# A change to a kernel

A Trainium2 kernel in raw Bass. Each change is traced through the code before it is run; then its result is given, and at the end why.

## The inputs

From the reference program:

~~~python
kernel_name = 'mk_xattn_seq_d2_seqx_r2_52de28'
~~~

The reference program's inputs, by name, type and shape:

~~~text
x: float32 [8, 512, 512]
ctx_1024: float32 [8, 512, 512]
fside_Bx1xSxS2_0: float32 [8, 1, 512, 512]
mask_Bx1x1xS2_ik0: int32 [8, 1, 1, 512]
mask_1x1xSxS_ik0: int32 [1, 1, 512, 512]
L0_xattn_w_q: float32 [512, 1024]
L0_xattn_w_k: float32 [512, 1024]
L0_xattn_w_v: float32 [512, 1024]
L0_xattn_w_o: float32 [1024, 512]
L0_xattn_ln_g: float32 [512]
L0_xattn_ln_b: float32 [512]
L1_xattn_sa_wq: float32 [512, 512]
L1_xattn_sa_bq: float32 [512]
L1_xattn_sa_wk: float32 [512, 512]
L1_xattn_sa_bk: float32 [512]
L1_xattn_sa_wv: float32 [512, 512]
L1_xattn_sa_bv: float32 [512]
L1_xattn_sa_wo: float32 [512, 512]
L1_xattn_sa_bo: float32 [512]
L1_xattn_ca_wq: float32 [512, 512]
L1_xattn_ca_bq: float32 [512]
L1_xattn_ca_wk: float32 [512, 512]
L1_xattn_ca_bk: float32 [512]
L1_xattn_ca_wv: float32 [512, 512]
L1_xattn_ca_bv: float32 [512]
L1_xattn_ca_wo: float32 [512, 512]
L1_xattn_ca_bo: float32 [512]
L1_xattn_ff_w1: float32 [2048, 512]
L1_xattn_ff_b1: float32 [2048]
L1_xattn_ff_w2: float32 [512, 2048]
L1_xattn_ff_b2: float32 [512]
L1_xattn_ln1_g: float32 [512]
L1_xattn_ln1_b: float32 [512]
L1_xattn_ln2_g: float32 [512]
L1_xattn_ln2_b: float32 [512]
L1_xattn_ln3_g: float32 [512]
L1_xattn_ln3_b: float32 [512]
~~~

## The kernel

This version passes the check below. Parts that the changes do not touch are left out, as marked.

~~~python
from contextlib import ExitStack, contextmanager
B, S, D, FF = 8, 512, 512, 2048
P = 128
NT = S // P
KT = D // P
NF = FF // P
AD = 512
NG = AD // P
COL = {"SA": 0, "CA": 12, "FF": 24, "ZERO": 40}
NCOL = 40
CONSTS = 4
ROW = {"L0": 0, "SA": 1, "CA": 2, "FF": 3}
class Stage:
    def __init__(self, name, dk, block, src, res, dst, context, bias, norm, eps, rows, cols):
        self.name, self.dk, self.block = name, dk, block
        self.src, self.res, self.dst = src, res, dst
        self.context, self.bias, self.norm, self.eps = context, bias, norm, eps
        self.rows, self.cols = rows, cols
        self.heads = AD // dk
        self.per_group = P // dk
        self.steps = self.heads * NT
        self.scale = float(dk) ** -0.5
STAGES = [
    Stage("L0a", 64, 0, "x", "x", "half", True, "side", False, 0.0, None, "ZERO"),
    Stage("L0b", 64, 4, "x", "half", "x1", True, "side", True, 1e-6, "L0", "ZERO"),
    Stage("SA", 32, 8, "x1", "x1", "x2", False, "mask", True, 1e-5, "SA", "SA"),
    Stage("CA", 32, 12, "x2", "x2", "x3", True, None, True, 1e-5, "CA", "CA"),
# ... lines 28 to 40 stand in the diff
    "SIDE",
    "MAX",
    "PV",
    "HEAD_LO",
    "X_HI",
    "GROUP_HI",
    "GROUP_LO",
# ... lines 48 to 51 left out
    "RES",
    "STATS",
    "VAR",
    "NORM",
# ... lines 56 to 61 stand in the diff
def timetable(st):
    T, NH = st.steps, st.heads
    wide = st.dk == 64
    ev = []
    def add(slot, step, what=0):
        ev.append((slot, step, what))
    def job(name, slots, later=0):
        for part, slot in enumerate(slots):
            add(slot, "JOB", (name, part))
        if name[0] != "OUT":
            add(slots[-1] + 1 + later, "J_HI", name)
            add(slots[-1] + 2 + later, "J_LO", name)
    for s in range(T):
# ... lines 75 to 92 stand in the diff
    span = T // NG
    for g in range(NG):
        at = span * (g - 1) + (0 if wide else 8)
        job(("Q", g), [at, at, at + 1, at + 1])
        k_at = at + (1 if wide else 2)
        job(("K", g), [k_at, k_at, k_at + 1, k_at + 1])
    if wide:
# ... lines 100 to 108 left out
    for tt in range(NT):
# ... lines 110 to 119 left out
        step = 1 if wide else 2
# ... lines 121 to 136 left out
    return sorted(ev, key=lambda e: (e[0], STEPS.index(e[1])))
def body_steps(st, prev, nxt):
    T = st.steps
    ev = []
    for slot, step, what in timetable(st):
# ... lines 142 to 149 left out
class Tally:
    def __init__(self, sem, unit=1, credit=0):
        self.sem, self.unit, self.credit = sem, unit, credit
        self.n, self.per, self.turn, self.marks = 0, 0, None, {}
    def next(self):
        self.n += 1
        return self.n - 1
    def mark(self, name):
        self.marks[name] = self.n - 1
    def marked(self, name):
        return self.marks.get(name)
    def done(self, n):
        v = self.unit * (n + 1) + self.credit
        return v if self.turn is None else self.turn * (self.per * self.unit) + v
class RingTally(Tally):
    def __init__(self, sems, unit=16, credit=0):
        Tally.__init__(self, None, unit, credit)
        self.sems = sems
    def slot(self, n):
        return n % len(self.sems)
    def sem_of(self, n):
        return self.sems[n % len(self.sems)]
    def done(self, n):
        R = len(self.sems)
        v = self.unit * (n // R + 1) + self.credit
        return v if self.turn is None else self.turn * (self.per // R * self.unit) + v
# ... lines 176 to 184 left out
        t.turn = None
        t.n += per * (count - 1)
        t.marks = {k: v + per * (count - 1) for k, v in t.marks.items()}
def build(nc, x, ctx_t, side, key_mask, pair_mask, w, rows, cols, out):
# ... lines 189 to 192 left out
    BIG = 3.0e38
# ... lines 194 to 197 left out
    with ExitStack() as stack:
        def sb(name, shape, dt=F32):
            return stack.enter_context(nc.sbuf_tensor(name, shape, dt))
        def sem(name):
            return stack.enter_context(nc.semaphore(name))
        W = sb("W", [P, 8, KT, D], F32R)
        R = sb("R", [P, 8, KT, D], F32R)
        cT = R[:, 0:2]
        VAL = R[:, 2:4].rearrange("p a k n -> p (a k n)").rearrange("p (k n) -> p k n", k=NT)
        PT = [R[:, 4 + 2 * i:6 + 2 * i] for i in range(2)]
        xT = sb("xT", [P, 2, KT, S], F32R)
        RAW = sb("RAW", [P, 8, D])
        xs, cs = RAW[:, 0:2], RAW[:, 2:4]
        FB = RAW[:, 4:8]
# ... lines 212 to 225 stand in the diff
        VE = sb("VE", [P, NT])
        RD = sb("RD", [P, NT])
        CONST = sb("CONST", [P, 3])
        EPS = {1e-6: 1, 1e-5: 2}
        HF = PR
        HH, HL = QK[:, :], QS.rearrange("p r c n -> p (r c) n")[:, 0:4]
        psS = stack.enter_context(nc.psum_tensor("psS", [P, 2, 512], F32))
        psT = stack.enter_context(nc.psum_tensor("psT", [P, 3, 512], F32))
        psJ = stack.enter_context(nc.psum_tensor("psJ", [P, 2, 512], F32))
        psV = stack.enter_context(nc.psum_tensor("psV", [P, 512], F32))
        xs_full = [sem(f"xs_full{i}") for i in range(2)]
        ws_full = [sem(f"ws_full{i}") for i in range(8)]
        cs_full = [sem(f"cs_full{i}") for i in range(2)]
# ... lines 239 to 246 left out
        x_hi = sem("x_hi")
        w_hi = sem("w_hi")
        w_lo = sem("w_lo")
        cs_hi = sem("cs_hi")
        cs_lo = sem("cs_lo")
        s_full = sem("s_full")
# ... lines 253 to 259 stand in the diff
        t_evac = sem("t_evac")
        pv_full = sem("pv_full")
        pv_half = sem("pv_half")
        pv_evac = sem("pv_evac")
        o_hi = sem("o_hi")
        o_lo = sem("o_lo")
        j_full = sem("j_full")
        j_hi = sem("j_hi")
        j_evac = sem("j_evac")
        mask_ready = sem("mask_ready")
        side_ready = sem("side_ready")
        res_ready = sem("res_ready")
        mv_ready = sem("mv_ready")
        var_eps = sem("var_eps")
        rstd = sem("rstd")
# ... lines 275 to 287 left out
        qs_zero = sem("qs_zero")
        def w_part(b, part):
            return (W if b < 4 else R)[:, 2 * (b % 4) + part]
        def f32(ap):
# ... lines 292 to 303 stand in the diff
            half, pair, n = name[1], name[2], st.heads // 2
            v = VAL[:, 2 * pair:2 * pair + 2].rearrange("p t (h c) -> p t h c", c=2 * st.dk)
            return v[:, :, half * n:(half + 1) * n, part * st.dk:(part + 1) * st.dk]
        def projected(st, n):
            return psJ[:, n % 2].rearrange("p (t h c) -> p t h c", t=2, c=st.dk)
# ... lines 309 to 311 left out
        def stage_loop(eng, tal, st, names, run, before_drain=lambda st: None):
            per = counts(st)
            names = names + (["cs", "cs_hi", "cs_lo"] if st.context else [])
            names = names + (["mask", "mask_ready", "side", "side_ready"] if st.bias == "side" else [])
            names = names + (["mv", "var", "rstd", "gain", "y_sum", "y_done"] if st.norm else [])
            names = names + (["res"] if st.cols != "ZERO" else [])
            run(prologue(st), 0)
            run(body_steps(st, False, True), 0)
            with turns(eng, B - 2, [(tal[k], per[k]) for k in dict.fromkeys(names) if k in tal]) as r:
                run(body_steps(st, True, True), r + 1)
            run(body_steps(st, True, False), B - 1)
            before_drain(st)
            run(drain(st), B - 1)
        block = stack.enter_context(nc.Block())
        @block.sync
        def _(sp):
            tal = dict(xs=RingTally(xs_full), x_hi=Tally(x_hi, credit=2), cs=RingTally(cs_full),
                       cs_lo=Tally(cs_lo, credit=2), ws=RingTally(ws_full), w_lo=Tally(w_lo, credit=8),
# ... lines 330 to 333 left out
            sp.dma_start(COLS[:, 0:NCOL], cols).then_inc(rows_full, 16)
            def load_x(src, b, tt):
                n = tal["x_hi"].next()
                sp.wait_ge(x_hi, tal["x_hi"].done(n - 2))
                i = tal["xs"].next()
                sp.dma_start(xs[:, tal["xs"].slot(i)], dram[src][b, tt * P:(tt + 1) * P, :]).then_inc(
                    tal["xs"].sem_of(i), 16)
            def load_w(src):
# ... lines 342 to 344 left out
                sp.dma_start(RAW[:, tal["ws"].slot(i)], src).then_inc(tal["ws"].sem_of(i), 16)
            def load_c(st, b, tt):
                n = tal["cs_lo"].next()
                sp.wait_ge(cs_lo, tal["cs_lo"].done(n - 2))
                i = tal["cs"].next()
                sp.dma_start(cs[:, tal["cs"].slot(i)], ctx_t[b, tt * P:(tt + 1) * P, :]).then_inc(
                    tal["cs"].sem_of(i), 16)
            def load_res(res, b, tt):
                i = tal["y"].next()
                sp.wait_ge(y_stored[tt], tal["y"].done(i - NT))
                sp.dma_start(Y[:, tt], dram[res][b, tt * P:(tt + 1) * P, :]).then_inc(y_full[tt], 16)
# ... lines 356 to 362 left out
            def ahead(st):
                sp.wait_ge(x_hi, tal["x_hi"].done(tal["x_hi"].n - 1))
                if st.context:
                    sp.wait_ge(cs_lo, tal["cs_lo"].done(tal["cs_lo"].n - 1))
                sp.wait_ge(s_evac, tal["s"].done(tal["s"].n - 1))
# ... lines 368 to 381 left out
            for st in STAGES:
                new_stage(tal, st)
                begin(st.rows, st.cols != "ZERO", tiles(st.block, 4))
                if st.bias == "mask":
                    for qt in range(NT):
                        i = tal["side"].next()
                        sp.dma_start(FB[:, qt].bitcast(I32), pair_mask[0, 0, qt * P:(qt + 1) * P, :]).then_inc(
                            tal["side"].sem_of(i), 16)
                def run(steps, batch):
                    for step, k, off in steps:
# ... lines 392 to 402 left out
                        elif step == "LOAD_MASK":
                            last = tal["side_ready"].marked(NT - 1)
                            if last is not None:
                                sp.wait_ge(side_ready, tal["side_ready"].done(last))
                            sp.dma_start(ROWS[:, 0].bitcast(I32), key_mask[b, 0, 0:1, :].to_broadcast([P, S])).then_inc(
                                mask_full, 16)
                        elif step == "LOAD_SIDE":
                            i = tal["side"].next()
                            last = tal["s"].marked(st.steps - NT + k)
                            if last is not None:
                                sp.wait_ge(s_evac, tal["s"].done(last))
                            sp.dma_start(FB[:, k], side[b, 0, k * P:(k + 1) * P, :]).then_inc(tal["side"].sem_of(i), 16)
# ... lines 415 to 435 left out
            with turns(sp, B - 2, [(tal[k], NT) for k in ("xs", "x_hi", "y", "y_done")]) as r:
# ... lines 437 to 441 left out
            ff_stores(B - 1)
            for tt in range(NT):
                sp.wait_ge(y_stored[tt], tal["y"].done(tal["y"].n - NT + tt))
# ... lines 445 to 451 stand in the diff
            pe.wait_ge(qs_zero, 1)
            def three(dst, a, b, first=True, last=True):
                nc.tensor.matmul(dst, a[0], b[0], start=first, stop=False)
                nc.tensor.matmul(dst, a[0], b[1], start=False, stop=False)
                return nc.tensor.matmul(dst, a[1], b[0], start=False, stop=last)
            def parts(t, kt, cols):
                return [t[:, p, kt, cols] for p in range(2)]
            def w_parts(b, kt, cols):
                return [w_part(b, p)[:, kt, cols] for p in range(2)]
            def x_turn(tt, psum=psT, ring="t", evac=t_evac, full=t_full):
                i = tal["xs"].next()
                n = tal[ring].next()
                pe.wait_ge(tal["xs"].sem_of(i), tal["xs"].done(i))
                pe.wait_ge(evac, tal[ring].done(n - 2))
                for kt in range(KT):
                    mm = nc.tensor.transpose(psum[:, n % 2, kt * P:(kt + 1) * P],
                                             xs[:, tal["xs"].slot(i), kt * P:(kt + 1) * P], ID[:, :])
                mm.then_inc(full, 1)
            def weights(count):
                for _ in range(count):
                    n = tal["w_lo"].next()
                pe.wait_ge(w_lo, tal["w_lo"].done(n))
            for st in STAGES:
                dk = st.dk
# ... lines 476 to 481 stand in the diff
                    h, qt = divmod(k, NT)
                    n = tal["s"].next()
                    if qt == 0:
                        i = tal["stack"].next()
                        pe.wait_ge(stacked, tal["stack"].done(i))
                    pe.wait_ge(s_evac, tal["s"].done(n - 2))
                    tile = slice(qt * P, (qt + 1) * P)
                    q, kk, k_lo = (QS[:, h % 2, c] for c in range(3))
                    if dk == 64:
                        nc.tensor.matmul(psS[:, n % 2], q[:, tile], kk, start=True, stop=False)
                        mm = nc.tensor.matmul(psS[:, n % 2], q[:, tile], k_lo, start=False, stop=True)
# ... lines 493 to 512 stand in the diff
                        pe.wait_ge(t_evac, tal["t"].done(tal["t"].marked(("turned", NT * h + NT - 1))))
                        pe.wait_ge(pv_evac, tal["pv"].done(n - 1))
                    if h % (st.heads // 2) == 0 and kt % 2 == 0:
                        made = tal["j"].marked(("V", h // (st.heads // 2), kt // 2))
                        pe.wait_ge(j_evac, tal["j"].done(made))
                    for p in range(2):
                        mm = nc.tensor.matmul(psV[0:2 * dk], VAL[:, kt, 2 * dk * h:2 * dk * (h + 1)],
                                              PT[h % 2][:, p, kt, :], start=(kt == 0 and p == 0),
                                              stop=(kt == NT - 1 and p == 1))
                    if kt == NT - 1:
                        mm.then_inc(pv_full, 1)
                def job(name, part):
                    if part == 0:
                        n = tal["j"].next()
                        tal["j"].mark(name)
                        if name == ("Q", 0):
                            pe.wait_ge(j_evac, tal["j"].done(tal["j"].marked(("x", NT - 1))))
                        if name == ("K", 0) and st.context:
                            pe.wait_ge(cs_lo, tal["cs_lo"].done(tal["cs_lo"].marked(NT - 1)))
                        if name == ("OUT", 0):
                            pe.wait_ge(o_lo, tal["o_lo"].done(tal["o_lo"].marked(NG - 1)))
                        pe.wait_ge(j_evac, tal["j"].done(n - 2))
                    n = tal["j"].n - 1
                    kind, last = name[0], part == KT - 1
                    if kind in "QK":
                        cols = slice(name[1] * P, (name[1] + 1) * P)
                        data, b = (xT, 0) if kind == "Q" else (src, 1)
                        mm = three(psJ[:, n % 2], w_parts(b, part, cols), parts(data, part, slice(0, S)), part == 0, last)
                    elif kind == "OUT":
                        tile = slice(name[1] * P, (name[1] + 1) * P)
                        mm = three(psJ[:, n % 2], parts(OT, part, tile), w_parts(3, part, slice(0, D)), part == 0, last)
                    else:
                        half, which = AD // 2, part // 2
                        tile = slice((2 * name[2] + which) * P, (2 * name[2] + which + 1) * P)
                        for kt in (0, 1) if part % 2 == 0 else (2, 3):
                            mm = three(psJ[:, n % 2, which * half:(which + 1) * half], parts(src, kt, tile),
                                       w_parts(2, kt, slice(name[1] * half, (name[1] + 1) * half)), kt == 0, kt == KT - 1)
                    if last:
                        mm.then_inc(j_full, 1)
                def run(steps, batch):
                    for step, k, _ in steps:
                        if step == "SCORE":
# ... lines 555 to 560 stand in the diff
                        elif step == "PV":
                            values(*k)
                        elif step == "JOB":
                            job(*k)
                        elif step == "C_LO":
                            tal["cs_lo"].next()
                            tal["cs_lo"].mark(k)
# ... lines 568 to 574 stand in the diff
            def up(f, x_last):
                n = tal["u"].next()
                if f == 0:
                    pe.wait_ge(t_evac, tal["t"].done(x_last))
                pe.wait_ge(h_full, tal["u"].done(n - 2))
                for kt in range(KT):
                    mm = three(psS[:, n % 2], w_parts(f // 4, kt, slice((f % 4) * P, (f % 4 + 1) * P)),
                               parts(xT, kt, slice(0, S)), kt == 0, kt == KT - 1)
                mm.then_inc(u_full, 1)
            def down(f):
# ... lines 585 to 590 left out
                for tt in range(NT):
                    h = [t[:, n % 4, tt * P:(tt + 1) * P] for t in (HH, HL)]
                    mm = three(acc[tt], h, w_parts(4 + f // 4, f % 4, slice(0, D)), f == 0, f == NF - 1)
                mm.then_inc(h_used, 1)
# ... lines 595 to 605 left out
            for tt in range(NT):
                x_turn(tt)
            with turns(pe, B - 1, [(tal["xs"], NT), (tal["t"], NT), (tal["u"], NF), (tal["h"], NF), (tal["acc"], NT)]):
                ff(tal["t"].n - 1, True)
# ... lines 610 to 616 stand in the diff
            act.sem_inc(h_full, 2)
            act.wait_ge(const_ready, CONSTS)
            act.wait_ge(rows_full, 16)
            def split_hi(dst, src, which, done):
                i = tal[which].next()
                act.wait_ge(tal[which].sem_of(i), tal[which].done(i))
                nc.scalar.activation(dst, src[:, tal[which].slot(i)], ACT.Copy).then_inc(done, 1)
            def x_hi_part(tt, psum=psT, ring="t", full=t_full):
                n = tal[ring].next()
                act.wait_ge(full, tal[ring].done(n))
                nc.scalar.activation(xT[:, 0, :, tt * P:(tt + 1) * P],
                                     psum[:, n % 2].rearrange("p (k t) -> p k t", k=KT), ACT.Copy).then_inc(x_hi, 1)
            for st in STAGES:
                dk = st.dk
                last = tal["j"].marked(("OUT", NT - 1))
                new_stage(tal, st)
                for b in range(4):
                    if b == 3 and last is not None:
                        act.wait_ge(j_full, tal["j"].done(last))
                    for kt in range(KT):
                        split_hi(w_part(b, 0)[:, kt], RAW, "ws", w_hi)
                def projection_hi(name):
# ... lines 639 to 642 left out
                    if kind == "Q" and used is not None:
                        act.wait_ge(stacked, tal["stack"].done(used))
                    act.wait_ge(j_full, tal["j"].done(n))
                    if kind in "QK":
                        col = bias_col(st, kind, g)
                        nc.scalar.activation(QK[:, 2 * "QK".index(kind)], psJ[:, n % 2], ACT.Identity,
                                             bias=COLS[:, col:col + 1]).then_inc(j_hi, 1)
                    else:
                        nc.scalar.activation(value_part(st, name, 0), projected(st, n), ACT.Copy).then_inc(j_hi, 1)
                def head_lo(h):
                    g, j = divmod(h, st.per_group)
                    n = tal["pv"].next()
                    act.wait_ge(pv_full, tal["pv"].done(n))
                    if j == 0:
# ... lines 657 to 682 stand in the diff
                            split_hi(cT[:, 0, k], cs, "cs", cs_hi)
                        elif step == "HEAD_LO":
                            head_lo(k)
                        elif step == "HEAD_SUM":
                            tal["pv_evac"].next()
                        elif step == "GROUP_HI":
                            group_hi(k)
                        elif step == "J_HI":
                            projection_hi(k)
                        elif step == "OUT_SUM":
                            tal["j"].next()
                            tal["j"].mark(("OUT", k))
# ... lines 695 to 701 stand in the diff
                if b == 3:
                    act.wait_ge(j_full, tal["j"].done(last))
                for kt in range(KT):
                    split_hi(w_part(b, 0)[:, kt], RAW, "ws", w_hi)
            def relu(f):
# ... lines 707 to 710 left out
                nc.scalar.activation(HF[:, n % 4], psS[:, n % 2], ACT.Relu,
                                     bias=COLS[:, COL["FF"] + f:COL["FF"] + f + 1]).then_inc(h_full, 1)
# ... lines 713 to 717 left out
                for tt in range(NT):
                    x_hi_part(tt)
            for f in range(NF):
                relu(f)
# ... lines 722 to 728 stand in the diff
                       y_sum=Tally(y_sum), mask_ready=Tally(mask_ready), mv=Tally(mv_ready), gain=Tally(y_gain))
            nc.vector.memset(CONST[:, 0:1], -0.5).then_inc(const_ready, 1)
            nc.vector.memset(CONST[:, 1:2], 1e-6).then_inc(const_ready, 1)
            nc.vector.memset(CONST[:, 2:3], 1e-5).then_inc(const_ready, 1)
            nc.vector.memset(COLS[:, NCOL:NCOL + NG], 0.0).then_inc(const_ready, 1)
            dve.sem_inc(s_evac, 2)
            dve.sem_inc(t_evac, 2)
            dve.sem_inc(pv_evac, 1)
            dve.sem_inc(j_evac, 2)
            dve.sem_inc(o_lo, 1)
            dve.sem_inc(acc_evac, NT)
            dve.sem_inc(w_lo, 8)
            dve.sem_inc(cs_lo, 2)
            dve.sem_inc(h_lo, 4)
            def gate():
                dve.sem_inc(gate_dve, 1)
            def x_lo_part(tt, psum=psT, ring="t", evac=t_evac):
                n = tal[ring].next()
                i = tal["x_hi"].next()
                dve.wait_ge(x_hi, tal["x_hi"].done(i))
                hi, lo = (xT[:, p, :, tt * P:(tt + 1) * P] for p in range(2))
                nc.vector.tensor_tensor(lo, psum[:, n % 2].rearrange("p (k t) -> p k t", k=KT), f32(hi),
                                        ALU.subtract).then_inc(evac, 1)
            def split_lo(dst, hi, src, ring, which, split, done):
                n = tal[which].next()
                dve.wait_ge(split, tal[which].done(n))
                nc.vector.tensor_tensor(dst, src[:, n % ring], f32(hi), ALU.subtract).then_inc(done, 1)
# ... lines 756 to 762 left out
            def normalise(tt):
# ... lines 764 to 767 left out
                nc.vector.scalar_tensor_tensor(out=Y[:, tt], in0=Y[:, tt], scalar=MV[:, tt, 0:1], in1=ROWS[:, 1],
                                               op0=ALU.subtract, op1=ALU.mult).then_inc(y_gain, 1)
                dve.wait_ge(rstd, tal["rstd"].done(n))
                dve.wait_ge(y_gain, tal["gain"].done(i))
                nc.vector.scalar_tensor_tensor(out=Y[:, tt], in0=Y[:, tt], scalar=RD[:, tt:tt + 1], in1=ROWS[:, 2],
                                               op0=ALU.mult, op1=ALU.add).then_inc(y_done, 1)
            rows_seen = 16
            for st in STAGES:
                dk = st.dk
# ... lines 777 to 783 left out
                if st.bias == "mask":
                    for qt in range(NT):
                        i = tal["side"].next()
                        dve.wait_ge(side_full[qt], tal["side"].done(i))
                        nc.vector.tensor_scalar(FB[:, qt], FB[:, qt].bitcast(I32), 0.0, -FILL, ALU.is_equal,
                                                ALU.mult).then_inc(conv_done, 1)
                    dve.wait_ge(conv_done, NT)
                    gate()
                def largest(k):
                    n = tal["s"].next()
                    if st.bias == "side" and k < NT:
                        i = tal["side_ready"].marked(k)
                        dve.wait_ge(side_ready, tal["side_ready"].done(i))
                    dve.wait_ge(s_full, tal["s"].done(n))
# ... lines 798 to 807 stand in the diff
                    tal["j_own"].next()
                    i = tal["j_hi"].next()
                    kind, g = name[0], name[1]
                    dve.wait_ge(j_hi, tal["j_hi"].done(i))
                    if kind in "QK":
                        col, qk = bias_col(st, kind, g), 2 * "QK".index(kind)
                        nc.vector.scalar_tensor_tensor(
                            out=QK[:, qk + 1], in0=psJ[:, n % 2], scalar=COLS[:, col:col + 1], in1=f32(QK[:, qk]),
                            op0=ALU.add, op1=ALU.subtract).then_inc(j_evac, 1)
                    else:
                        nc.vector.tensor_tensor(value_part(st, name, 1), projected(st, n), f32(value_part(st, name, 0)),
                                                ALU.subtract).then_inc(j_evac, 1)
# ... lines 820 to 828 stand in the diff
                    dve.wait_ge(o_hi, tal["o_hi"].done(i))
                    nc.vector.scalar_tensor_tensor(
                        out=OT[:, 1, g], in0=OG[:, :], scalar=COLS[:, col:col + 1], in1=f32(OT[:, 0, g]),
                        op0=ALU.add, op1=ALU.subtract).then_inc(o_lo, 1)
                def out_sum(tt):
                    n = tal["j"].next()
                    tal["j_own"].next()
                    tal["j_own"].mark(tt)
                    i = tal["y"].next()
                    dve.wait_ge(j_full, tal["j"].done(n))
                    if st.cols != "ZERO":
                        m = tal["res"].next()
                        dve.wait_ge(res_ready, tal["res"].done(m))
                    else:
                        dve.wait_ge(y_full[tt], tal["y"].done(i))
                    nc.vector.tensor_tensor(Y[:, tt], psJ[:, n % 2], Y[:, tt], ALU.add).then_inc(j_evac, 1)
                def run(steps, batch):
                    for step, k, _ in steps:
                        if step == "P_LO":
                            h, qt = divmod(k, NT)
                            n = tal["t"].next()
# ... lines 850 to 864 stand in the diff
                            tal["side_ready"].mark(k)
                            dve.wait_ge(side_full[k], tal["side"].done(i))
                            if k == 0:
                                dve.wait_ge(mask_ready, tal["mask_ready"].done(tal["mask_ready"].n - 1))
                            nc.vector.scalar_tensor_tensor(out=FB[:, k], in0=FB[:, k], scalar=1.0 / st.scale, in1=ROWS[:, 0],
                                                           op0=ALU.mult, op1=ALU.add).then_inc(side_ready, 1)
                        elif step == "MAX":
# ... lines 872 to 884 left out
                        elif step == "NORM":
                            if st.norm:
                                normalise(k)
                            else:
                                dve.wait_ge(j_evac, tal["j_own"].done(tal["j_own"].marked(k)))
                                dve.sem_inc(y_norm, 1)
                        elif step == "ROWMASK":
                            i = tal["mask"].next()
                            tal["mask_ready"].next()
# ... lines 894 to 900 stand in the diff
            for b in range(8):
                for kt in range(KT):
                    split_lo(w_part(b, 1)[:, kt], w_part(b, 0)[:, kt], RAW, 8, "w_hi", w_hi, w_lo)
            rows_seen += 48
            dve.wait_ge(rows_full, rows_seen)
            def hidden(f):
# ... lines 907 to 912 left out
                dve.wait_ge(h_hi, tal["hi"].done(m))
                nc.vector.tensor_tensor(HL[:, n % 4], HF[:, n % 4], f32(HH[:, n % 4]), ALU.subtract).then_inc(h_lo, 1)
            def sums():
                dve.wait_ge(h_used, tal["used"].done(tal["used"].n - 1))
                for tt in range(NT):
# ... lines 918 to 920 left out
                    dve.wait_ge(res_ready, tal["res"].done(m))
# ... lines 922 to 938 left out
            per = dict(x_hi=NT, t=NT, h=NF, used=NF, hi=NF, res=NT, acc_own=NT, rstd=NT, y_sum=NT, mv=NT, gain=NT)
# ... lines 940 to 943 left out
                statistics(tt)
            for tt in range(NT):
                normalise(tt)
# ... lines 947 to 957 stand in the diff
            def issued(which):
                last_op[0] = which
                tal[which].next()
            nc.gpsimd.memset(ID[:, :], 0.0).then_inc(ident_zero, 1)
            pool.wait_ge(ident_zero, 1)
            nc.gpsimd.affine_select(out=ID[:, :], in_=ID[:, :], compare_op=ALU.not_equal, fill=1.0, base=0,
# ... lines 964 to 968 left out
            def gate():
                pool.sem_inc(gate_pool, 1)
            def residual(tt):
# ... lines 972 to 975 left out
                nc.gpsimd.tensor_tensor(Y[:, tt], Y[:, tt], ROWS[:, 0], ALU.add).then_inc(res_ready, 1)
            def deviation(tt, eps):
# ... lines 978 to 985 left out
                nc.gpsimd.tensor_tensor(RD[:, tt:tt + 1], VE[:, tt:tt + 1], CONST[:, 0:1], ALU.pow).then_inc(rstd, 1)
            rows_seen = 16
            for st in STAGES:
                new_stage(tal, st)
                if st.name == "SA":
                    pool.wait_ge(s_full, tal["s"].done(tal["s"].n - 1))
# ... lines 992 to 997 left out
                def stack_piece(h, piece):
                    if piece == 0:
                        if h % st.per_group == 0:
                            split = tal["j"].marked(("K", h // st.per_group))
                            pool.wait_ge(j_evac, tal["j"].done(split))
                        used = tal["s"].marked((h - 2) % st.heads * NT + NT - 1)
                        if used is not None:
                            pool.wait_ge(s_full, tal["s"].done(used))
# ... lines 1006 to 1008 left out
                    dk, j = st.dk, h % st.per_group
                    src = f32(QK[j * dk:(j + 1) * dk])
                    dst = QS[:, h % 2]
                    pair = [src[:, 0:3:2], src[:, 1:3], src[:, 3] if dk == 64 else src[:, 0:4:3]][piece]
                    to = dst[0:dk, 2] if dk == 64 and piece == 2 else dst[piece * dk:(piece + 1) * dk, 0:2]
                    nc.gpsimd.tensor_scalar(to, pair, 1.0, 1.0, ALU.mult, ALU.mult).then_inc(stacked, 1)
                def run(steps, batch):
                    for step, k, _ in steps:
                        if step == "SCORE":
                            tal["s"].next()
                            tal["s"].mark(k)
                        elif step in ("J_LO", "X_LO", "OUT_SUM"):
                            tal["j"].next()
# ... lines 1022 to 1040 stand in the diff
            pool.wait_ge(rows_full, rows_seen)
            for tt in range(NT):
                residual(tt)
            with turns(pool, B - 1, [(tal[k], NT) for k in ("y", "mv", "var", "res", "rstd")]):
# ... lines 1045 to 1093 left out
~~~

## The check

Each version is built for the chip and then run in the instruction-level simulator with its race detector on. The run must end, and the outputs must be finite and agree with the reference within bounds. A version can fail by a data race, a semaphore race, a deadlock, NaN or inf, wrong values, a read of memory that it has not written, or a refusal by the build. The simulator fills memory that was never written with NaN and refuses most reads of bytes that still belong to an earlier tile.

## Change 1, to the kernel above

~~~diff
--- before.py
+++ after.py
@@ -28,13 +28,16 @@
 ]
 FF_BLOCK, FF_EPS = 16, 1e-5
 STEPS = [
-    "PROB",
     "P_LO",
+    "RECIP",
+    "SPREAD",
     "X_LO",
     "HEAD_SUM",
     "J_LO",
     "OUT_SUM",
+    "SCALE",
     "P_HI",
+    "PASS",
     "EXP",
     "SCORE",
     "X_TURN",
@@ -56,6 +59,7 @@
     "ROWMASK",
     "JOB",
     "TURN",
+    "R_TURN",
     "LOAD_X", "LOAD_C", "LOAD_MASK", "LOAD_SIDE", "LOAD_RES",
     "STORE",
 ]
@@ -75,18 +79,23 @@
         add(s, "SCORE", s)
         add(s, "MAX", s)
         add(s + 1, "EXP", s)
-        add(s + 2, "PROB", s)
-        add(s + 3, "TURN", s)
-        add(s + 4, "P_HI", s)
-        add(s + 5, "P_LO", s)
+        add(s + 2, "TURN", s)
+        add(s + 3, "P_HI", s)
+        add(s + 4, "P_LO", s)
     for h in range(NH):
         for kt in range(NT):
-            add(NT * h + (9, 9, 10, 10)[kt], "PV", (h, kt))
-        add(NT * h + 11, "HEAD_LO", h)
-        add(NT * h + 12, "HEAD_SUM", h)
+            add(NT * h + (8, 8, 9, 9)[kt], "PV", (h, kt))
+        add(NT * h + 10, "HEAD_LO", h)
+        add(NT * h + 11, "HEAD_SUM", h)
         if h % st.per_group == st.per_group - 1:
-            add(NT * h + 13, "GROUP_HI", h // st.per_group)
-            add(NT * h + 14, "GROUP_LO", h // st.per_group)
+            g = h // st.per_group
+            add(NT * h + 5, "RECIP", g)
+            add(NT * h + 6, "SPREAD", g)
+            add(NT * h + 10, "R_TURN", g)
+            add(NT * h + 11, "PASS", g)
+            add(NT * h + 12, "SCALE", g)
+            add(NT * h + 13, "GROUP_HI", g)
+            add(NT * h + 14, "GROUP_LO", g)
         for piece in range(3):
             first = (-4, -3, -2) if wide else (-3, -2, -2)
             add(NT * h + (first[piece] if h % st.per_group == 0 else piece - 5), "STACK", (h, piece))
@@ -212,14 +221,15 @@
         QK = sb("QK", [P, 4, S], F32R)
         QS = sb("QS", [P, 2, 3, S], F32R)
         PR = sb("PR", [P, 4, S])
+        RB = PR[:, 3]
         OT = sb("OT", [P, 2, NG, S], F32R)
         OG = sb("OG", [P, S])
         Y = sb("Y", [P, NT, D])
         ROWS = sb("ROWS", [P, 3, D])
         COLS = sb("COLS", [P, NCOL + NG])
         MN = sb("MN", [P, 8])
-        SM = sb("SM", [P, 8])
-        RS = sb("RS", [P, 8])
+        SM = sb("SM", [P, 2, 4 * NT])
+        RS = sb("RS", [P, 2, 4 * NT])
         ID = sb("ID", [P, P])
         ST = sb("ST", [P, NT, 6])
         MV = sb("MV", [P, NT, 2])
@@ -253,7 +263,7 @@
         s_evac = sem("s_evac")
         exp_done = sem("exp_done")
         recip_done = sem("recip_done")
-        p_ready = sem("p_ready")
+        r_spread = sem("r_spread")
         stacked = sem("stacked")
         t_full = sem("t_full")
         t_hi = sem("t_hi")
@@ -292,12 +302,25 @@
             return ap.bitcast(F32)
         def counts(st):
             T, H = st.steps, st.heads
-            return dict(xs=NT, x_hi=NT, cs=KT, cs_hi=KT, cs_lo=KT, s=T, s_full=T, exp=T, recip=T, p=T, t=T, t_hi=T,
-                        pv=H, pv_half=H, pv_evac=H, o_hi=NG, o_lo=NG, j=2 * NG + 3 * NT, j_own=2 * NG + 3 * NT,
+            return dict(xs=NT, x_hi=NT, cs=KT, cs_hi=KT, cs_lo=KT, s=T, s_full=T, exp=T, recip=NG, spread=NG, t=T + NG, t_hi=T,
+                        pv=H, pv_half=H, pv_own=H, pv_evac=H, t_own=T + NG, o_hi=NG, o_lo=NG, j=2 * NG + 3 * NT, j_own=2 * NG + 3 * NT,
                         j_hi=2 * NG + NT, stack=H, pieces=3 * H, mask=1, mask_ready=1, side=NT, side_ready=NT, res=NT, y=NT, mv=NT,
                         var=NT, rstd=NT, y_norm=NT, gain=NT, y_done=NT, y_sum=NT)
-        def turned(st, k):
-            return psT[:, 1 if k == st.steps - 1 else k % 3]
+        def turned(place):
+            return psT[:, place]
+        def places(st):
+            order = sorted([(k + 2, 0, k) for k in range(st.steps)] +
+                           [(NT * (g + 1) * st.per_group - NT + 10, 1, ("R", g)) for g in range(NG)])
+            return {what: i % 3 for i, (_, _, what) in enumerate(order)}
+        def beside(st):
+            return (7, 15) if st.dk == 64 else (7,)
+        def prob(st, k):
+            if k in beside(st):
+                return PR[:, 3]
+            return PR[:, (k - sum(1 for b in beside(st) if b < k)) % 3]
+        def row_sums(st, t, g):
+            n = st.per_group * NT
+            return t[:, g % 2, 0:n].rearrange("p (t j) -> p t j", j=st.per_group)
         def bias_col(st, which, g):
             return COL[st.cols] + (0 if st.cols == "ZERO" else "QKV".index(which) * NG) + g
         def value_part(st, name, part):
@@ -445,7 +468,7 @@
         @block.tensor
         def _(pe):
             tal = dict(xs=RingTally(xs_full), w_lo=Tally(w_lo, credit=8), cs_lo=Tally(cs_lo, credit=2), s=Tally(s_evac, credit=2),
-                       p=Tally(p_ready), t=Tally(t_evac, credit=2), pv=Tally(pv_evac, credit=1),
+                       exp=Tally(exp_done), spread=Tally(r_spread), t=Tally(t_evac, credit=2), pv=Tally(pv_evac, credit=1),
                        o_lo=Tally(o_lo, credit=1), j=Tally(j_evac, credit=2), stack=Tally(stacked, unit=3))
             pe.sem_inc(h_used, 4)
             pe.wait_ge(ident_ready, 1)
@@ -476,6 +499,8 @@
                 src = cT if st.context else xT
                 new_stage(tal, st)
                 weights(4 * KT)
+                if tal["t"].n:
+                    pe.wait_ge(t_evac, tal["t"].done(tal["t"].n - 1))
                 if st.dk == 32:
                     pe.wait_ge(qs_zero, 2)
                 def score(k):
@@ -493,20 +518,29 @@
                     else:
                         mm = nc.tensor.matmul(psS[:, n % 2], q[:, tile], kk, start=True, stop=True)
                     mm.then_inc(s_full, 1)
-                def turn(k):
-                    n = tal["t"].next()
-                    i = tal["p"].next()
-                    pe.wait_ge(p_ready, tal["p"].done(i))
-                    slot = 1 if k == st.steps - 1 else k % 3
-                    last = tal["t"].marked(("slot", slot))
+                place = places(st)
+                def turn_place(what):
+                    tal["t"].next()
+                    last = tal["t"].marked(("place", place[what]))
                     if last is not None:
                         pe.wait_ge(t_evac, tal["t"].done(last))
-                    tal["t"].mark(("slot", slot))
+                    tal["t"].mark(("place", place[what]))
+                    return turned(place[what])
+                def turn(k):
+                    i = tal["exp"].next()
+                    pe.wait_ge(exp_done, tal["exp"].done(i))
+                    dst = turn_place(k)
                     for kt in range(NT):
-                        mm = nc.tensor.transpose(turned(st, k)[:, kt * P:(kt + 1) * P], PR[:, k % 4, kt * P:(kt + 1) * P],
-                                                 ID[:, :])
+                        mm = nc.tensor.transpose(dst[:, kt * P:(kt + 1) * P], prob(st, k)[:, kt * P:(kt + 1) * P], ID[:, :])
                     mm.then_inc(t_full, 1)
                     tal["t"].mark(("turned", k))
+                def turn_reciprocals(g):
+                    i = tal["spread"].next()
+                    pe.wait_ge(r_spread, tal["spread"].done(i))
+                    dst = turn_place(("R", g))
+                    for tt in range(NT):
+                        mm = nc.tensor.transpose(dst[:, tt * P:(tt + 1) * P], RB[:, tt * P:(tt + 1) * P], ID[:, :])
+                    mm.then_inc(t_full, 1)
                 def values(h, kt):
                     if kt == 0:
                         n = tal["pv"].next()
@@ -555,6 +589,8 @@
                             score(k)
                         elif step == "TURN":
                             turn(k)
+                        elif step == "R_TURN":
+                            turn_reciprocals(k)
                         elif step == "X_TURN":
                             x_turn(k, psJ, "j", j_evac, j_full)
                             tal["j"].mark(("x", k))
@@ -568,7 +604,7 @@
                         elif step == "GROUP_LO":
                             tal["o_lo"].next()
                             tal["o_lo"].mark(k)
-                stage_loop(pe, tal, st, ["xs", "s", "p", "t", "pv", "o_lo", "j", "stack"], run)
+                stage_loop(pe, tal, st, ["xs", "s", "exp", "spread", "t", "pv", "o_lo", "j", "stack"], run)
             tal.update(u=Tally(h_full, credit=2), h=Tally(h_lo, credit=4), acc=Tally(acc_evac, credit=NT))
             weights(8 * KT)
             acc = [psJ[:, 0], psJ[:, 1], psV[:, :], psT[:, 2]]
@@ -610,7 +646,7 @@
             ff(tal["t"].n - 1, False)
         @block.scalar
         def _(act):
-            tal = dict(ws=RingTally(ws_full), cs=RingTally(cs_full), t=Tally(t_full), s=Tally(s_evac, credit=2), pv=Tally(pv_full),
+            tal = dict(ws=RingTally(ws_full), cs=RingTally(cs_full), t=Tally(t_full), t_own=Tally(t_evac, credit=2), s=Tally(s_evac, credit=2), pv=Tally(pv_full),
                        o_lo=Tally(o_lo, credit=1), pv_evac=Tally(pv_evac, credit=1), j=Tally(j_full),
                        stack=Tally(stacked, unit=3))
             act.sem_inc(x_hi, 2)
@@ -657,26 +693,35 @@
                         i = tal["o_lo"].next()
                         act.wait_ge(o_lo, tal["o_lo"].done(i - 1))
                     nc.scalar.activation(OG[j * dk:(j + 1) * dk, :], psV[dk:2 * dk], ACT.Copy).then_inc(pv_half, 1)
+                place = places(st)
                 def group_hi(g):
                     last = tal["j"].marked(("OUT", NT - 1))
                     if g == 0 and last is not None:
                         act.wait_ge(j_full, tal["j"].done(last))
                     col = bias_col(st, "V", g)
-                    act.wait_ge(pv_evac, tal["pv_evac"].done(tal["pv_evac"].n - 1))
+                    act.wait_ge(t_evac, tal["t_own"].done(tal["t_own"].marked(("R", g))))
                     nc.scalar.activation(OT[:, 0, g], OG[:, :], ACT.Identity, bias=COLS[:, col:col + 1]).then_inc(o_hi, 1)
                 def run(steps, batch):
                     for step, k, _ in steps:
                         if step == "EXP":
                             n = tal["s"].next()
                             act.wait_ge(s_evac, tal["s"].done(n))
-                            nc.scalar.activation(PR[:, k % 4], PR[:, k % 4], ACT.Exp, bias=MN[:, k % 8:k % 8 + 1], scale=-1.0,
-                                                 accum_out=SM[:, k % 8:k % 8 + 1]).then_inc(exp_done, 1)
+                            h, qt = divmod(k, NT)
+                            g, j = divmod(h, st.per_group)
+                            nc.scalar.activation(prob(st, k), prob(st, k), ACT.Exp, bias=MN[:, k % 8:k % 8 + 1], scale=-1.0,
+                                                 accum_out=row_sums(st, SM, g)[:, qt, j:j + 1]).then_inc(exp_done, 1)
                         elif step == "P_HI":
                             h, qt = divmod(k, NT)
                             n = tal["t"].next()
+                            tal["t_own"].next()
                             act.wait_ge(t_full, tal["t"].done(n))
                             nc.scalar.activation(PT[h % 2][:, 0, :, qt * P:(qt + 1) * P],
-                                                 turned(st, k).rearrange("p (k t) -> p k t", k=NT), ACT.Copy).then_inc(t_hi, 1)
+                                                 turned(place[k]).rearrange("p (k t) -> p k t", k=NT),
+                                                 ACT.Copy).then_inc(t_hi, 1)
+                        elif step == "PASS":
+                            tal["t"].next()
+                            tal["t_own"].next()
+                            tal["t_own"].mark(("R", k))
                         elif step == "X_HI":
                             x_hi_part(k, psJ, "j", j_full)
                         elif step == "C_HI":
@@ -695,7 +740,7 @@
                         elif step == "STACK" and k[1] == 2:
                             tal["stack"].next()
                             tal["stack"].mark(k[0])
-                stage_loop(act, tal, st, ["t", "s", "pv", "o_lo", "pv_evac", "j", "stack"], run)
+                stage_loop(act, tal, st, ["t", "t_own", "s", "pv", "o_lo", "pv_evac", "j", "stack"], run)
             tal.update(u=Tally(u_full), h=Tally(h_lo, credit=4))
             last = tal["j"].marked(("OUT", NT - 1))
             for b in range(8):
@@ -722,7 +767,7 @@
         @block.vector
         def _(dve):
             tal = dict(x_hi=Tally(x_hi, credit=2), w_hi=Tally(w_hi), cs_hi=Tally(cs_hi), s=Tally(s_full), exp=Tally(exp_done),
-                       t_hi=Tally(t_hi), t=Tally(t_full), pv_half=Tally(pv_half), pv=Tally(pv_full), o_hi=Tally(o_hi),
+                       t_hi=Tally(t_hi), t=Tally(t_full), pv_half=Tally(pv_half), pv_own=Tally(pv_evac, credit=1), o_hi=Tally(o_hi),
                        j=Tally(j_full), j_hi=Tally(j_hi), j_own=Tally(j_evac, credit=2),
                        acc_own=Tally(acc_evac, credit=NT), mask=Tally(mask_full, unit=16), side=RingTally(side_full),
                        side_ready=Tally(side_ready), y=RingTally(y_full), res=Tally(res_ready), rstd=Tally(rstd),
@@ -798,10 +843,10 @@
                     if st.bias:
                         gate()
                         nc.vector.tensor_tensor_reduce(
-                            out=PR[:, k % 4], in0=psS[:, n % 2], in1=FB[:, k % NT], scale=-st.scale, scalar=BIG,
+                            out=prob(st, k), in0=psS[:, n % 2], in1=FB[:, k % NT], scale=-st.scale, scalar=BIG,
                             op0=ALU.add, op1=ALU.min, accum_out=MN[:, k % 8:k % 8 + 1]).then_inc(s_evac, 1)
                     else:
-                        nc.vector.tensor_scalar(PR[:, k % 4], psS[:, n % 2], -st.scale, None, ALU.mult, ALU.min,
+                        nc.vector.tensor_scalar(prob(st, k), psS[:, n % 2], -st.scale, None, ALU.mult, ALU.min,
                                                 accum_out=MN[:, k % 8:k % 8 + 1]).then_inc(s_evac, 1)
                 def projection_lo(name):
                     n = tal["j"].next()
@@ -820,9 +865,20 @@
                 def head_sum(h):
                     j = h % st.per_group
                     n = tal["pv_half"].next()
+                    tal["pv_own"].next()
                     og = OG[j * dk:(j + 1) * dk, :]
                     dve.wait_ge(pv_half, tal["pv_half"].done(n))
                     nc.vector.tensor_tensor(og, psV[0:dk], og, ALU.add).then_inc(pv_evac, 1)
+                place = places(st)
+                def row_reciprocals(g):
+                    i = tal["exp"].marked(NT * ((g + 1) * st.per_group - 1) + NT - 1)
+                    dve.wait_ge(exp_done, tal["exp"].done(i))
+                    nc.vector.reciprocal(row_sums(st, RS, g), row_sums(st, SM, g)).then_inc(recip_done, 1)
+                def scale_group(g):
+                    n = tal["t"].next()
+                    dve.wait_ge(t_full, tal["t"].done(n))
+                    dve.wait_ge(pv_evac, tal["pv_own"].done(tal["pv_own"].n - 1))
+                    nc.vector.tensor_tensor(OG[:, :], turned(place["R", g]), OG[:, :], ALU.mult).then_inc(t_evac, 1)
                 def group_lo(g):
                     i = tal["o_hi"].next()
                     col = bias_col(st, "V", g)
@@ -850,15 +906,18 @@
                             i = tal["t_hi"].next()
                             dve.wait_ge(t_hi, tal["t_hi"].done(i))
                             hi, lo = (PT[h % 2][:, p, :, qt * P:(qt + 1) * P] for p in range(2))
-                            nc.vector.tensor_tensor(lo, turned(st, k).rearrange("p (k t) -> p k t", k=NT), f32(hi),
+                            nc.vector.tensor_tensor(lo, turned(place[k]).rearrange("p (k t) -> p k t", k=NT), f32(hi),
                                                     ALU.subtract).then_inc(t_evac, 1)
                         elif step == "X_LO":
                             tal["j_own"].next()
                             x_lo_part(k, psJ, "j", j_evac)
-                        elif step == "PROB":
-                            n = tal["exp"].next()
-                            dve.wait_ge(exp_done, tal["exp"].done(n))
-                            nc.vector.reciprocal(RS[:, k % 8:k % 8 + 1], SM[:, k % 8:k % 8 + 1]).then_inc(recip_done, 1)
+                        elif step == "EXP":
+                            tal["exp"].next()
+                            tal["exp"].mark(k)
+                        elif step == "RECIP":
+                            row_reciprocals(k)
+                        elif step == "SCALE":
+                            scale_group(k)
                         elif step == "SIDE":
                             i = tal["side"].next()
                             tal["side_ready"].next()
@@ -894,7 +953,7 @@
                             dve.wait_ge(mask_full, tal["mask"].done(i))
                             nc.vector.tensor_scalar(ROWS[:, 0], ROWS[:, 0].bitcast(I32), 0.0, -FILL, ALU.is_equal,
                                                     ALU.mult).then_inc(mask_ready, 1)
-                stage_loop(dve, tal, st, ["x_hi", "s", "exp", "t_hi", "t", "pv_half", "o_hi", "j", "j_hi", "j_own", "y"],
+                stage_loop(dve, tal, st, ["x_hi", "s", "exp", "t_hi", "t", "pv_half", "pv_own", "o_hi", "j", "j_hi", "j_own", "y"],
                            run)
             tal.update(h=Tally(h_full, credit=2), used=Tally(h_used, credit=4), hi=Tally(h_hi))
             acc = [psJ[:, 0], psJ[:, 1], psV[:, :], psT[:, 2]]
@@ -947,11 +1006,11 @@
         @block.gpsimd
         def _(pool):
             tal = dict(recip=Tally(recip_done), y=RingTally(y_full), mv=Tally(mv_ready), var=Tally(var_eps),
-                       j=Tally(j_evac, credit=2), s=Tally(s_full), p=Tally(p_ready), pieces=Tally(stacked),
+                       j=Tally(j_evac, credit=2), s=Tally(s_full), spread=Tally(r_spread), t=Tally(t_full), pieces=Tally(stacked),
                        res=Tally(res_ready), rstd=Tally(rstd))
             last_op = [None]
             def settle(shifts):
-                sems = dict(p=p_ready, pieces=stacked, res=res_ready, rstd=rstd)
+                sems = dict(spread=r_spread, pieces=stacked, res=res_ready, rstd=rstd)
                 if last_op[0] and (shifts or last_op[0] == "pieces"):
                     own = tal[last_op[0]]
                     pool.wait_ge(sems[last_op[0]], own.done(own.n - 1))
@@ -1022,19 +1081,25 @@
                             tal["j"].mark(k)
                         elif step == "STACK":
                             stack_piece(*k)
-                        elif step == "PROB":
+                        elif step in ("TURN", "R_TURN"):
+                            tal["t"].next()
+                            if step == "TURN" and k in beside(st):
+                                tal["t"].mark("beside")
+                        elif step == "SPREAD":
                             n = tal["recip"].next()
                             settle(False)
                             pool.wait_ge(recip_done, tal["recip"].done(n))
-                            gate()
-                            issued("p")
-                            nc.gpsimd.tensor_scalar(PR[:, k % 4], PR[:, k % 4], RS[:, k % 8:k % 8 + 1], 1.0, ALU.mult,
-                                                    ALU.mult).then_inc(p_ready, 1)
+                            if tal["t"].marked("beside") is not None:
+                                pool.wait_ge(t_full, tal["t"].done(tal["t"].marked("beside")))
+                            issued("spread")
+                            wide = row_sums(st, RS, k).unsqueeze(3).to_broadcast([P, NT, st.per_group, st.dk])
+                            nc.gpsimd.tensor_scalar(RB[:, :].rearrange("p (t j d) -> p t j d", t=NT, j=st.per_group), wide,
+                                                    1.0, 1.0, ALU.mult, ALU.mult).then_inc(r_spread, 1)
                         elif step == "RES" and st.cols != "ZERO":
                             residual(k)
                         elif step == "VAR" and st.norm:
                             deviation(k, st.eps)
-                stage_loop(pool, tal, st, ["recip", "j", "s", "p", "pieces"] + (["y"] if st.cols != "ZERO" else []), run)
+                stage_loop(pool, tal, st, ["recip", "j", "s", "spread", "t", "pieces"] + (["y"] if st.cols != "ZERO" else []), run)
                 if st.cols == "ZERO":
                     tal["y"].n += B * NT
             rows_seen += 48
~~~

### Trace

1. Diff, in order.
- STEPS: PROB goes; RECIP, SPREAD, SCALE, PASS and R_TURN come in.
- Timetable: TURN at k+2, P_HI at k+3, P_LO at k+4; PV at 4h+8/9, HEAD_LO at 4h+10, HEAD_SUM at 4h+11. With h the last head of g: RECIP 4h+5, SPREAD 4h+6, R_TURN 4h+10, PASS 4h+11, SCALE 4h+12.
- Buffers: RB = PR[:, 3]; SM and RS become [P, 2, 16].
- Semaphores: p_ready becomes r_spread; counts gives t=T+NG.
- Helpers: `turned(place)`, `places`, `beside`, `prob`, `row_sums`.
- PE: stage-start t_evac wait, `turn_place`, `turn` on exp_done, `turn_reciprocals`.
- ACT: group_hi on t_evac, EXP into `prob` and SM, PASS.
- DVE: row_reciprocals, scale_group, pv_own, EXP tally.
- Pool: TURN/R_TURN tally, SPREAD instead of the multiply.

2. Space. The large tensors are W 65536, R 65536, xT 16384, RAW 16384, QK 8192, QS 12288, PR 8192, OT 16384, OG 2048, Y 8192 and ROWS 6144, which is 225280 bytes. The small ones after the change are COLS 176, MN 32, SM 128, RS 128, ID 512, ST 96, MV 32, VE 16, RD 16 and CONST 12, which is 1148. The sum of 226428 is under 229376. SM and RS grew by 192 bytes; RB is a view. Any carveout is the same as in the version that builds.

3. PR slots 0 to 2. Is PR overwritten while PE still transposes it? Wide stage, T=32, beside (7,15): k=0,1,2 use 0,1,2; k=8 uses (8-1)%3=1, last used by k=4. k=29 uses 27%3=0, and the next batch's k=0 uses 0. MAX(k) waits `s_full`; SCORE(k) is at PE slot k, and TURN(k-3) at slot k-1 comes earlier. Matmuls complete in program order, so the read has ended. SA has 63 entries in the ring, also a multiple of 3. Closed by `dve.wait_ge(s_full, ...)`.

4. PR[:, 3], shared by RB. Wide: MAX(7) slot 7, TURN(7) 9, SPREAD(0) 10 behind `pool.wait_ge(t_full, ...marked("beside"))`, R_TURN(0) 14, MAX(15) 15 behind SCORE(15), TURN(15) 17, SPREAD(1) 18, R_TURN(1) 22. SPREAD(2) waits for RECIP(2), hence EXP(23), hence SCORE(23), after R_TURN(1). SPREAD(3) hangs on SCORE(31), after R_TURN(2) at 30. R_TURN(3) at 38 wraps to 6, before SCORE(7). SA: SPREAD at 18, 34, 50, 66; R_TURN at 22, 38, 54, 70, of which 70 wraps to 6. Ordered.

5. SM and RS. EXP writes SM[g%2]; RECIP(g) waits exp_done of the group's last k. Group g+2's EXP waits s_evac of a MAX well after RECIP(g) on DVE. RS[g%2] is rewritten after SCALE(g), which waits t_full, which follows r_spread. NG=4 is even, so halves alternate across batches. SA uses 16 columns, the whole half.

6. Layout and operands. RB row = query, column = (j, d); its transpose is row j*dk+d, column = query, matching OG. SCALE reads one PSUM input and OG, and writes SBUF. SPREAD touches SBUF only, with immediate scalars. Legal.

7. OG and psV. HEAD_SUM(h) at 4h+11 precedes SCALE, which also waits `pv_evac`; group_hi waits t_evac of ("R", g). HEAD_LO of the next group at 4h+14 waits o_lo of GROUP_LO at DVE slot 4h+14, which depends on GROUP_HI at 13. Not circular.

8. Orders of t. PE: TURN(s-2), then R_TURN. ACT: P_HI, then PASS, one slot later. DVE: P_LO, then SCALE, two slots later. The relative orders agree, so counts of t_full and t_evac match.

9. Banks of psT, wide. R(0) has index 13, R(3) index 35, place 2. Inside a batch, R_TURN at slot s waits for P_LO at DVE slot s, the first step there: it closes. At the wrap, slot 6: R(3) follows TURN(4) (place 1), and place 2 was last TURN(2), whose P_LO is at slot 6: it closes. TURN(5), place 2, slot 7, waits for SCALE(3) in DVE slot 8. DVE passes MAX(7) on the way, but SCORE(7) precedes TURN in PE slot 7. No cycle among the printed lines.

10. Banks of psT, SA. T=64, R slots 16(g+1)+6 = 22, 38, 54, 70. Sorted order: k=0..20 have indices 0..20, R(0) 21, R(1) 38, R(2) 55, k=63 has 66, R(3) has 67. 68 entries is not a multiple of 3. `i % 3` gives R(3) place 1, k=63 place 0.
Wrap at slot 2: TURN(0), place 0, waits P_LO(63) at DVE slot 67-64=3. DVE must pass MAX(2), and SCORE(2) already stands before TURN(0). That one gets through.

11. Wrap at slot 6 in SA. Steady body of batch 1: PE runs SCORE(6), TURN(4), then R_TURN(3) of batch 0 (70-64=6). TURN(4) has index 4, place 1, and marks ("place", 1). R_TURN(3), also place 1, meets `last = tal["t"].marked(("place", place[what]))`, which is TURN(4), and runs `pe.wait_ge(t_evac, tal["t"].done(last))`. Which instruction supplies it? P_LO(4), at `add(s + 4, "P_LO", s)`, DVE slot 8.

12. Can DVE reach slot 8? Slot 7 holds MAX(7), where `largest` runs `dve.wait_ge(s_full, tal["s"].done(n))`. s_full for k=7 comes only from SCORE(7), PE slot 7, behind the blocked R_TURN(3) on the same queue. The initial credit of 2 is on s_evac, not on s_full. Cycle: R_TURN(3) needs P_LO(4), which is behind MAX(7), which needs SCORE(7), which is behind R_TURN(3).

13. Does the unseen merge in body_steps matter? If R_TURN(3) stood ahead of TURN(4) in slot 6, TURN(4) would wait on place 1 for SCALE(3), at 4·15+12=72, slot 8, again behind MAX(7). The cycle remains either way. Batch 0's body has no previous batch, so it passes; the next body stops.

14. PE stage start waits for all t_evac, which drains earlier stages; CA is wide as in step 9. Pool's dropped `gate()` raises gate_pool, for which no printed tally exists; its waiters, if any, are left out.

15. Weighing. Memory reuse in PR, SM, RS and OG is ordered by printed waits, and L0a and L0b should run. The fault is certain on every schedule: in SA, R(3) and TURN(4) share psT bank 1 in the same slot, while release lies two slots later on DVE behind a score PE has yet to issue. The forecast is a deadlock in the second batch of SA.

Verdict before the run: it deadlocks (chance of passing: 5 in 100).

### Result

The version deadlocked.

~~~text
DeadlockException: Deadlock detected!
simulate(): machine quiescent with 14 timeline(s) still parked — deadlock:
  Core 0: PE waits for DVE, DVE waits for PE.
  The program has branches, so an instruction said to be still to come may never run.
  Core 0: PE is stuck at I-6920 (Matmult, kernel.py:542): t_evac (Sem142) is 649 and must be >= 650. DVE I-20977 (TensorTensor, kernel.py:909) adds 1 on each pass of its loop, and DVE is stuck in that loop at I-21054; 356 more instructions would add to it.
  Core 0: DVE is stuck at I-21054 (EventSemaphore, just before kernel.py:845): s_full (Sem134) is 583 and must be >= 584. PE I-6746 (Matmult, kernel.py:519) adds 1 on each pass of its loop, and PE is stuck in that loop at I-6920; 319 more instructions would add to it.
  Core 0: PL is stuck at I-25422 (RegisterAlu, just before kernel.py:1073): s_full (Sem134) is 583 and must be >= 584. PE I-6746 (Matmult, kernel.py:519) adds 1 on each pass of its loop, and PE is stuck in that loop a
~~~

## Trying a fix

Step 11 found it: the PE line's t_evac 649 short of 650 is TURN(4)'s P_LO in SA's second batch, and the DVE line's s_full 583 short of 584 is SCORE(7). PL, its line cut, waits likewise. `places` must number by wrapped slot, which moves R(3) off TURN(4)'s bank.

~~~diff
--- before.py
+++ after.py
@@ -310,6 +310,6 @@
             return psT[:, place]
         def places(st):
-            order = sorted([(k + 2, 0, k) for k in range(st.steps)] +
-                           [(NT * (g + 1) * st.per_group - NT + 10, 1, ("R", g)) for g in range(NG)])
+            order = sorted([((k + 2) % st.steps, 0, k) for k in range(st.steps)] +
+                           [((NT * (g + 1) * st.per_group - NT + 10) % st.steps, 1, ("R", g)) for g in range(NG)])
             return {what: i % 3 for i, (_, _, what) in enumerate(order)}
         def beside(st):
~~~

TURN(4) gets index 6, bank 0, and R(3) index 7, bank 1, last used by TURN(2) two slots earlier. At SA's seam TURN(61) and TURN(63) share bank 1, also two slots apart, so each release precedes the blocking MAX. The banks of the wide stages rotate too; CA's last entry lands in bank 1, so FF's first x_turn into bank 0 stays guarded. A value error or race beyond SA's second batch may remain hidden. Chance of passing: 88 in 100.

The patched version passed the check.

The run passed with other bank numbers alone, which bears out the cause, and the batch wraps of SA and CA both went through. One sentence of the try is too wide: in the wide stages only TURN(0) to TURN(4) and R(3) change bank, and every other entry keeps its own. No chip has run the patched version. The patch cures the fault: the same turns and the same wait lines remain, and only the bank numbers from `places` differ, and with them which earlier turn each wait names. Nothing of the change is given up, and no wait line is added. Another mend, not run, is to move R(3) alone to bank 2, again in `places`: a change in `turn_place` alone would leave DVE reading the old bank, since it takes its own from `places` too. The race feared beyond SA's second batch did not appear.

## Why change 1 failed

A place may be taken only if its last user's release stands ahead of anything that needs PE's later work; the rule follows from the printed in-order queues and waits. Before the change every entry was a score's turn, `k % 3` with the last one on place 1, so P_LO came in time. A chip would hang too: the waits are unsatisfiable, and the Trainium skill's "Debugging Trainium Hangs" lists that as a cause.

The trace in hindsight. Steps 10 to 12 decided it. Step 14 is false where it calls CA wide as in step 9: `Stage("CA", 32, 12, ...)` has dk=32, so CA's turns stand at SA's slots and `places(st)` gives it the same collision of R(3) and TURN(4). The verdict does not change, because SA comes first and stops there; the repair to `places` covers both stages. Step 9 is borne out: L0a and L0b finished, since s_full stands past 512. Step 13 met the left-out merge in `body_steps` by trying both orders; kernel.py:542, the transpose in `turn_reciprocals`, shows the first, R_TURN(3) after TURN(4). Step 14 left the dropped Pool `gate()` open because no waiter of it is printed. The patched version passes without that call, so the check does not need it.

To carry over. When a software-pipelined loop hands out ring places from a static order, check at the wrap, in the order in which the steady body issues the events, that no place's release stands behind a wait for work still queued behind the one that wants the place. Numbering the events in that wrapped order is one way to get there, and the seam of the numbering still needs the same check.
